# A change to a kernel

A Trainium2 kernel in Tile. Each change is traced through the code before it is run; then its result is given, and at the end why.

## The inputs

From the reference program:

~~~python
kernel_name = 'mk_decoder_postln_d1_seqx_r4_37e981'
~~~

The reference program's inputs, by name, type and shape:

~~~text
x: float32 [16, 128, 256]
ctx_512: float32 [16, 128, 128]
itok_BxS2xS_0_7: int32 [16, 128, 128]
L0_attn_W_q: float32 [512, 256]
L0_attn_W_k: float32 [512, 256]
L0_attn_W_v: float32 [256, 256]
L0_attn_W_alpha_w: float32 [512, 256]
L0_attn_W_alpha_b: float32 [512]
L0_attn_W_o: float32 [256, 256]
L0_xattn_proj_in: float32 [8, 512, 256]
L0_xattn_proj_out: float32 [8, 256, 512]
L0_ffn_w1_w: float32 [1024, 256]
L0_ffn_w1_s: float32 [1024]
L0_ffn_w2_w: float32 [1024, 256]
L0_ffn_w2_s: float32 [1024]
L0_ffn_h1_w: float32 [1024, 1024]
L0_ffn_h1_s: float32 [1024]
L0_ffn_h2_w: float32 [1024, 1024]
L0_ffn_h2_s: float32 [1024]
L0_ffn_w3_w: float32 [256, 1024]
L0_ffn_w3_s: float32 [256]
~~~

## The kernel

This version passes the check below.

~~~python
import math
from contextlib import ExitStack, contextmanager
import concourse.bass as bass
import concourse.tile as tile
from concourse import mybir
from concourse.masks import make_identity
from concourse._compat import with_exitstack
F32 = mybir.dt.float32
F32R = mybir.dt.float32r
I32 = mybir.dt.int32
AF = mybir.ActivationFunctionType
ALU = mybir.AluOpType
AX = mybir.AxisListType
PSUM = bass.MemoryType.PSUM
DRAM = bass.MemoryType.DRAM
P = 128
LN_EPS = 1e-05
LOG_EPS = 1e-08
@with_exitstack
def decoder_layer(
    ctx: ExitStack,
    tc: tile.TileContext,
    x: bass.AP,
    xT: bass.AP,
    ctxw: bass.AP,
    itok: bass.AP,
    waqkT: bass.AP,
    wvT: bass.AP,
    wab: bass.AP,
    woT: bass.AP,
    pinT: bass.AP,
    poutT: bass.AP,
    w1T: bass.AP,
    w2T: bass.AP,
    h1T: bass.AP,
    h2T: bass.AP,
    fs: bass.AP,
    w3T: bass.AP,
    w3s: bass.AP,
    out: bass.AP,
    B: int,
):
    nc = tc.nc
    NT, D = x.shape
    S = NT // B
    HD = wab.shape[0]
    H = P // B
    DH = HD // H
    E = 8
    K = ctxw.shape[1]
    DX = pinT.shape[1] // E
    F = w1T.shape[1]
    ND, NX, NF = D // P, DX // P, F // P
    BLK = 512
    NBLK = NT // BLK
    TS = P // B
    NTT = BLK // P
    BS = BLK // B
    VS = 2
    SCALE = 1.0 / math.sqrt(DH)
    WT = 1024
    const = ctx.enter_context(tc.tile_pool(name="const", bufs=1))
    w1pool = ctx.enter_context(tc.tile_pool(name="w1pool", bufs=24))
    dram = ctx.enter_context(tc.tile_pool(name="dram", bufs=1, space=DRAM))
    nc.scalar.preload_act_table_set("natural_log_exp_and_others")
    ident = const.tile([P, P], F32, name="ident")
    make_identity(nc, ident)
    nident = const.tile([P, P], F32R, name="nident")
    nc.scalar.activation(nident, ident, AF.Copy, scale=-1.0)
    ones = const.tile([P, 1], F32, name="ones")
    nc.gpsimd.memset(ones, 1.0)
    sumh = []
    for u in range(2):
        t = const.tile([P, 2 * B], F32, name=f"sumh_{u}")
        nc.gpsimd.memset(t, 0.0)
        o = t[:, u * B : (u + 1) * B]
        nc.gpsimd.memset(o, 1.0)
        nc.gpsimd.affine_select(
            out=o, in_=o, compare_op=ALU.is_ge, fill=0.0, base=0,
            pattern=[[-H, B]], channel_multiplier=1,
        )
        nc.gpsimd.affine_select(
            out=o, in_=o, compare_op=ALU.is_ge, fill=0.0, base=H - 1,
            pattern=[[H, B]], channel_multiplier=-1,
        )
        sumh.append(t)
    blk = []
    for u, v in ((0, -1.0), (2, 1.0)):
        t = const.tile([P, 32], F32, name=f"blk_{u}")
        nc.gpsimd.memset(t, 0.0)
        nc.gpsimd.memset(t[0:DH, u : u + 1], v)
        nc.gpsimd.memset(t[DH:P, u + 1 : u + 2], v)
        blk.append(t)
    pick = []
    for u in range(2):
        t = const.tile([P, 3 * H + 32], F32, name=f"pick_{u}")
        nc.gpsimd.memset(t, 0.0)
        nc.gpsimd.tensor_copy(
            t[:, 3 * H : 4 * H].rearrange("p (c h) -> p c h", h=2),
            ident.rearrange("p (c h) -> p c h", h=32)[:, :, 2 * u : 2 * u + 2],
        )
        pick.append(t)
    mhalf = const.tile([P, 1], F32, name="mhalf")
    nc.gpsimd.memset(mhalf, -0.5)
    wo_sb = const.tile([P, ND, D], F32, name="wo_sb")
    fs_sb = const.tile([P, 4, NF], F32, name="fs_sb")
    s_sb = {n: fs_sb[:, k, :] for k, n in enumerate(("w1", "w2", "h1", "h2"))}
    flag = const.tile([1, 1], I32, name="flag")
    vt_dram = [dram.tile([B, TS, D], F32, name=f"vt_{i}") for i in range(NT // P)]
    x2_dram = [dram.tile([P, D], F32, name=f"x2_{i}") for i in range(NT // P)]
    def f32(ap):
        return ap.bitcast(F32)
    def layernorm(pool, dst, r, act):
        st = pool.tile([P, 6], F32, tag="ln_st", name="ln_st", bufs=2)
        nc.vector.bn_stats(st, r)
        mv = pool.tile([P, 2], F32, tag="ln_mv", name="ln_mv", bufs=2)
        nc.vector.bn_aggr(mv, st)
        ve = pool.tile([P, 1], F32, tag="ln_ve", name="ln_ve", bufs=2)
        nc.gpsimd.tensor_scalar(ve, mv[:, 1:2], LN_EPS, 1.0, ALU.add, ALU.mult)
        rs = pool.tile([P, 1], F32, tag="ln_rs", name="ln_rs", bufs=2)
        nc.gpsimd.tensor_tensor(rs, ve, mhalf, ALU.pow)
        if act:
            nm = pool.tile([P, 1], F32, tag="ln_nm", name="ln_nm", bufs=2)
            nc.gpsimd.tensor_scalar(nm, mv[:, 0:1], rs, -1.0, ALU.mult, ALU.mult)
            nc.scalar.activation(dst, r, AF.Identity, scale=rs, bias=nm)
        else:
            nc.vector.tensor_scalar(dst, r, mv[:, 0:1], rs, ALU.subtract, ALU.mult)
    def tile_rows(i):
        return slice(i * P, (i + 1) * P)
    acc = {}
    accp = ctx.enter_context(tc.tile_pool(name="accp", bufs=8))
    def rows(i):
        return slice((i % NTT) * P, (i % NTT + 1) * P)
    def load_x2(fp, j):
        if j + 1 == NBLK:
            return [acc[j * NTT + i] for i in range(NTT)]
        x2 = fp.tile([P, NTT, D], F32, tag="x2", name=f"x2_{j}")
        for i in range(NTT):
            nc.sync.dma_start(out=x2[:, i, :], in_=x2_dram[j * NTT + i])
        return [x2[:, i, :] for i in range(NTT)]
    def last_norm(fp):
        for i in range((NBLK - 1) * NTT, NBLK * NTT):
            layernorm(fp, acc[i], acc[i], False)
    def split_transpose(ps, x2, i, hl):
        pt = ps.tile([P, ND, P], F32, tag="m", name=f"pf_{i}")
        for c in range(ND):
            nc.tensor.transpose(pt[:, c, :], x2[:, c * P : (c + 1) * P], ident)
        nc.scalar.copy(hl[0][:, :, rows(i)], pt)
        nc.vector.tensor_tensor(
            hl[1][:, :, rows(i)], pt, f32(hl[0][:, :, rows(i)]), ALU.subtract
        )
    with ExitStack() as es:
        w2pool = es.enter_context(tc.tile_pool(name="w2pool", bufs=8))
        sp = es.enter_context(tc.tile_pool(name="sp", bufs=2))
        ps_w = es.enter_context(tc.tile_pool(name="ps_w", bufs=5, space=PSUM))
        ps_y = es.enter_context(tc.tile_pool(name="ps_y", bufs=2, space=PSUM))
        ps_m = es.enter_context(tc.tile_pool(name="ps_m", bufs=1, space=PSUM))
        def big(name, dt=F32):
            return sp.tile([P, WT], dt, tag="raw", name=name, bufs=2)
        def mid(name, dt=F32):
            return sp.tile([P, BLK], dt, tag="mid", name=name, bufs=8)
        def work(name):
            return ps_w.tile([P, BLK], F32, tag="w", name=name)
        def load_split(src, pool, c, name, low, eng=None, one=False, cuts=None):
            n = src.shape[1]
            full = pool.tile([P, WT], F32R, tag="w", name=f"{name}_h")
            if one:
                lo = full[:, c * n : 2 * c * n]
            else:
                lo = pool.tile([P, WT], F32R, tag="w", name=f"{name}_l")[:, : c * n]
            raw = big(f"raw_{name}")[:, : c * n]
            raw, hi, lo = (
                t.rearrange("p (c n) -> p c n", c=c) for t in (raw, full[:, : c * n], lo)
            )
            srcv = src.rearrange("(c p) n -> p c n", p=P)
            at = 0
            for w in cuts or (n,):
                ns = slice(at, at + w)
                at += w
                (eng or nc.sync).dma_start(out=raw[:, :, ns], in_=srcv[:, :, ns])
                nc.scalar.copy(hi[:, :, ns], raw[:, :, ns])
                low.tensor_tensor(lo[:, :, ns], raw[:, :, ns], f32(hi[:, :, ns]), ALU.subtract)
            return hi, lo
        def split(raw, hi, lo, low):
            nc.scalar.copy(hi, raw)
            low.tensor_tensor(lo, raw, f32(hi), ALU.subtract)
        def pair(pool, name):
            return [
                pool.tile([P, WT], F32R, tag="w", name=f"{name}_{n}").rearrange(
                    "p (c n) -> p c n", c=ND
                )
                for n in "hl"
            ]
        xs = {0: pair(w2pool, "x0")}
        x0r = big("raw_x0").rearrange("p (c n) -> p c n", c=ND)
        xTv = xT.rearrange("(c p) n -> p c n", p=P)
        waqkv = waqkT.rearrange("(c p) (q n) -> p c q n", p=P, n=3 * P)
        wa, wq, wk = (pair(w1pool, n) for n in ("wa", "wq", "wk"))
        half = BLK // 2
        def x0_half(i):
            ns = slice(i * half, (i + 1) * half)
            nc.sync.dma_start(out=x0r[:, :, ns], in_=xTv[:, :, ns])
            split(x0r[:, :, ns], xs[0][0][:, :, ns], xs[0][1][:, :, ns], nc.vector)
        def waqk_piece(c):
            raw = f32(
                sp.tile([P, WT], F32R, tag=f"x1{'hl'[c % 2]}", name=f"raw_waqk_{c}")
            )[:, : ND * 3 * P].rearrange("p (c w n) -> p c w n", c=ND, n=P)
            nc.sync.dma_start(
                out=raw, in_=waqkv[:, :, c].rearrange("p c (w n) -> p c w n", n=P)
            )
            cs = slice(c * P, (c + 1) * P)
            for w, (t, low) in enumerate(((wa, nc.vector), (wq, nc.gpsimd), (wk, nc.vector))):
                split(raw[:, :, w], t[0][:, :, cs], t[1][:, :, cs], low)
        x0_half(0)
        waqk_piece(0)
        nc.sync.dma_start(out=fs_sb, in_=fs.rearrange("p (k f) -> p k f", f=NF))
        wab2 = mid("wab2")[0:2, :]
        nc.sync.dma_start(out=wab2, in_=wab.partition_broadcast(2))
        for c in range(1, 4):
            waqk_piece(c)
        wv = load_split(wvT, w1pool, ND, "wv", nc.gpsimd, one=True)
        x0_half(1)
        row = const.tile([2, 2], F32, name="row")
        nc.gpsimd.memset(row, 1.0)
        nc.gpsimd.affine_select(
            out=row[:, 0:1], in_=row[:, 0:1], compare_op=ALU.is_ge, fill=-1.0, base=0,
            pattern=[[0, 1]], channel_multiplier=-1,
        )
        nc.gpsimd.affine_select(
            out=row[:, 1:2], in_=row[:, 1:2], compare_op=ALU.is_ge, fill=0.0, base=-1,
            pattern=[[0, 1]], channel_multiplier=1,
        )
        wab_h = mid("wab_h", F32R)[0:2, :]
        nc.scalar.copy(wab_h, wab2)
        nc.vector.tensor_scalar(wab2, wab2, row[:, 1:2], None, ALU.mult)
        wab_t = w1pool.tile([P, WT], F32R, tag="w", name="wab_t")
        wab_s, ones2 = wab_t[0:2, :HD], wab_t[0:2, HD : HD + BLK]
        nc.vector.scalar_tensor_tensor(
            wab_s, f32(wab_h), row[:, 0:1], wab2, ALU.mult, ALU.add
        )
        nc.gpsimd.tensor_copy(ones2, ones[0:2, :].to_broadcast([2, BLK]))
        def load_rest():
            for j in range(1, NBLK):
                xs[j] = load_split(
                    xT[:, j * BLK : (j + 1) * BLK], w2pool, ND, f"x{j}", nc.gpsimd
                )
            nc.sync.dma_start(out=wo_sb, in_=woT.rearrange("(c p) o -> p c o", p=P))
        load_rest()
        pin, pout = {}, {}
        def load_expert(e, pool):
            pin[e] = load_split(
                pinT[:, e * DX : (e + 1) * DX], pool, ND, f"pin{e}", nc.gpsimd
            )
            yield
            pout[e] = load_split(
                poutT[e * DX : (e + 1) * DX, :], pool, NX, f"pout{e}", nc.gpsimd
            )
            yield
        abT = const.tile([P, 2, S], F32, name="abT")
        m = const.tile([P, S + 1], F32, name="m")
        nc.gpsimd.memset(m[:, 0:1], -1e30)
        l = const.tile([P, S + 1], F32, name="l")
        nc.gpsimd.memset(l[:, 0:1], 0.0)
        alpha = const.tile([P, S], F32, name="alpha")
        beta = const.tile([P, S], F32, name="beta")
        def passes(ps, terms, last=None, first=True):
            mm = []
            for lh, ll, rh, rl in terms:
                mm += [(lh, rh), (lh, rl), (ll, rh)]
            if last:
                mm.append(last)
            for n, (a, b) in enumerate(mm):
                nc.tensor.matmul(ps, lhsT=a, rhs=b, start=(first and n == 0), stop=(n == len(mm) - 1), skip_group_check=True)
        def project(n0, n):
            xh, xl = xs[n0 // BLK]
            cols = slice(n0 % BLK, n0 % BLK + n)
            red = ps_y.tile([P, BLK], F32, tag="y", name=f"red_{n0}")[:, :n]
            held = []
            def sums():
                for u in range(2):
                    for c, t in held:
                        nc.tensor.matmul(
                            red[32 * c : 32 * (c + 1), :], lhsT=blk[u], rhs=t[u],
                            start=(u == 0), stop=(u == 1), skip_group_check=True,
                        )
                held.clear()
            for c in range(HD // P):
                cs = slice(c * P, (c + 1) * P)
                def terms(w):
                    return [
                        (w[0][:, k, cs], w[1][:, k, cs], xh[:, k, cols], xl[:, k, cols])
                        for k in range(ND)
                    ]
                pa = work(f"pa_{n0}_{c}")[:, :n]
                passes(pa, terms(wa), (wab_s[:, cs], ones2[:, :n]))
                z = mid(f"z_{n0}_{c}")[:, :n]
                nc.scalar.activation(z, pa, AF.Abs)
                nc.scalar.activation(z, z, AF.Exp, scale=-1.0)
                nc.scalar.activation(z, z, AF.Ln, bias=1.0)
                nc.vector.scalar_tensor_tensor(z, pa, 0.0, z, ALU.max, ALU.add)
                yield
                pq = work(f"pq_{n0}_{c}")[:, :n]
                passes(pq, terms(wq))
                q = mid(f"q_{n0}_{c}")[:, :n]
                nc.scalar.activation(q, pq, AF.Copy, scale=SCALE)
                pk = work(f"pk_{n0}_{c}")[:, :n]
                passes(pk, terms(wk))
                nc.vector.tensor_tensor(q, pk, q, ALU.mult)
                held.append((c, (z, q)))
                if c % 2 == 1:
                    sums()
                yield
            for i in range(n0 // P, (n0 + n) // P):
                ts = slice(i * P - n0 // BLK * BLK, (i + 1) * P - n0 // BLK * BLK)
                pv = work(f"pv_{i}")[:, :D]
                passes(
                    pv,
                    [(xh[:, k, ts], xl[:, k, ts], wv[0][:, k], wv[1][:, k]) for k in range(ND)],
                )
                sv = sp.tile([P, D], F32, tag="sv", name=f"sv_{i}", bufs=2)
                nc.vector.tensor_scalar(sv, pv, 0.0, 0.5, ALU.is_ge, ALU.subtract)
                nc.vector.scalar_tensor_tensor(sv, sv, 2.0 * LOG_EPS, pv, ALU.mult, ALU.add)
                nc.sync.dma_start(out=vt_dram[i].rearrange("b t d -> t b d"), in_=sv)
                if i % 2:
                    yield
            rs = mid(f"rs_{n0}")[:, :n]
            nc.scalar.copy(rs, red)
            rv = rs.rearrange("p (t b) -> p b t", b=B)
            nt = n // B
            pab = ps_m.tile([P, 2, nt], F32, tag="m", name=f"pab_{n0}")
            for u in range(2):
                for q in range(4):
                    for g in range(4):
                        nc.tensor.matmul(
                            pab[32 * g : 32 * (g + 1), u, :],
                            lhsT=pick[u][:, (3 - q) * H : (3 - q) * H + 32],
                            rhs=rv[:, 4 * g + q, :],
                            start=(q == 0), stop=(q == 3), skip_group_check=True,
                        )
            nc.scalar.copy(abT[:, :, n0 // B : n0 // B + nt], pab)
            coefficients(n0 // B, nt)
            yield
        def coefficients(t0, nt):
            c = slice(t0, t0 + nt)
            n = slice(t0 + 1, t0 + nt + 1)
            a, b = abT[:, 0, c], abT[:, 1, c]
            nc.vector.tensor_tensor_scan(
                m[:, n], a, b, m[:, t0 : t0 + 1], ALU.add, ALU.max
            )
            g = sp.tile([P, nt], F32, tag="cg", name=f"g_{t0}")
            nc.vector.tensor_tensor(g, a, m[:, c], ALU.add)
            nc.vector.tensor_tensor(g, g, m[:, n], ALU.subtract)
            nc.scalar.activation(g, g, AF.Exp)
            eb = sp.tile([P, nt], F32, tag="ce", name=f"eb_{t0}")
            nc.vector.tensor_tensor(eb, b, m[:, n], ALU.subtract)
            nc.scalar.activation(eb, eb, AF.Exp)
            nc.vector.tensor_tensor_scan(
                l[:, n], g, eb, l[:, t0 : t0 + 1], ALU.mult, ALU.add
            )
            rl = sp.tile([P, nt], F32, tag="cr", name=f"rl_{t0}")
            nc.vector.reciprocal(rl, l[:, n])
            nc.vector.tensor_tensor(beta[:, c], eb, rl, ALU.mult)
            nc.vector.tensor_tensor(g, g, l[:, c], ALU.mult)
            nc.vector.tensor_tensor(alpha[:, c], g, rl, ALU.mult)
        gates, x1s, mark, dmark = {}, {}, {}, {}
        def load_gates(j):
            gates[j] = sp.tile([P, E, NTT], F32, tag="gate", name=f"gate_{j}")
            for i in range(NTT):
                ts = slice((j * NTT + i) * P, (j * NTT + i + 1) * P)
                wt = sp.tile([P, K], F32, tag="wt", name=f"wt_{j}_{i}")
                nc.sync.dma_start(out=wt, in_=ctxw[ts, :])
                en = sp.tile([P, K], I32, tag="en", name=f"en_{j}_{i}")
                nc.sync.dma_start(out=en, in_=itok[ts, :])
                mk = sp.tile([P, K], F32, tag="mk", name=f"mk_{j}_{i}", bufs=2)
                for e in range(E):
                    nc.vector.scalar_tensor_tensor(
                        mk, en, float(e), wt, ALU.is_equal, ALU.mult,
                        accum_out=gates[j][:, e, i : i + 1],
                    )
        def attention_out(i, py):
            j = i // NTT
            ys = sp.tile([P, D], F32, tag="ys", name=f"ys_{i}", bufs=1)
            nc.scalar.copy(ys, py)
            pyT = ps_m.tile([P, ND, P], F32, tag="m", name=f"pyT_{i}")
            for c in range(ND):
                nc.tensor.transpose(pyT[:, c, :], ys[:, c * P : (c + 1) * P], ident)
            yT = sp.tile([P, ND, P], F32, tag="yT", name=f"yT_{i}", bufs=1)
            nc.scalar.copy(yT, pyT)
            po = ps_m.tile([P, D], F32, tag="m", name=f"po_{i}")
            for c in range(ND):
                nc.tensor.matmul(
                    po, lhsT=yT[:, c, :], rhs=wo_sb[:, c, :],
                    start=(c == 0), stop=(c == ND - 1),
                )
            x1 = acc[i]
            nc.vector.tensor_tensor(x1, po, x1, ALU.add)
            layernorm(sp, x1, x1, True)
            if i % NTT == 0:
                x1s[j] = [
                    sp.tile([P, ND, BLK], F32R, tag=f"x1{n}", name=f"x1{n}_{j}") for n in "hl"
                ]
            pt = ps_m.tile([P, ND, P], F32, tag="m", name=f"pt_{i}")
            for c in range(ND):
                nc.tensor.transpose(pt[:, c, :], x1[:, c * P : (c + 1) * P], ident)
            cs = slice((i % NTT) * P, (i % NTT + 1) * P)
            nc.scalar.copy(x1s[j][0][:, :, cs], pt)
            nc.vector.tensor_tensor(x1s[j][1][:, :, cs], pt, f32(x1s[j][0][:, :, cs]), ALU.subtract)
        def scan():
            y = py = v = None
            for t in range(S):
                i, s = t // TS, t % TS
                if t % VS == 0:
                    vb = sp.tile([P, VS * D], F32, tag="v", name=f"v_{t}", bufs=3)
                    nc.sync.dma_start(
                        out=vb,
                        in_=vt_dram[i][:, s : s + VS, :]
                        .rearrange("b t d -> b (t d)")
                        .unsqueeze(1)
                        .to_broadcast([B, H, VS * D]),
                    )
                    v = vb.rearrange("p (t d) -> p t d", d=D)
                if s == 0:
                    acc[i] = accp.tile([P, D], F32, tag="acc", name=f"acc_{i}")
                    nc.sync.dma_start(out=acc[i], in_=x[tile_rows(i), :])
                    py = ps_y.tile([P, D], F32, tag="y", name=f"py_{i}")
                if t % 4 == 0:
                    ys = []
                vt = v[:, t % VS, :]
                yn = sp.tile([P, D], F32, tag="y", name=f"y_{t}", bufs=5)
                if t == 0:
                    nc.scalar.activation(yn, vt, AF.Copy, scale=beta[:, t : t + 1])
                else:
                    p = sp.tile([P, D], F32, tag="p", name=f"p_{t}", bufs=2)
                    if t < 8:
                        nc.gpsimd.tensor_scalar(p, vt, beta[:, t : t + 1], None, ALU.mult)
                    else:
                        nc.scalar.activation(p, vt, AF.Copy, scale=beta[:, t : t + 1])
                    pe = sp.tile([P, D], F32, tag="pe", name=f"pe_{t}", bufs=1)
                    nc.scalar.activation(pe, p, AF.Abs)
                    u = sp.tile([P, D], F32, tag="u", name=f"u_{t}", bufs=1)
                    mark[t] = nc.scalar.activation(u, y, AF.Abs, scale=alpha[:, t : t + 1]).ins
                    sm = sp.tile([P, D], F32, tag="sm", name=f"sm_{t}", bufs=1)
                    nc.vector.scalar_tensor_tensor(
                        sm, y, alpha[:, t : t + 1], p, ALU.mult, ALU.add
                    )
                    nc.vector.tensor_tensor(u, u, pe, ALU.max)
                    nc.vector.scalar_tensor_tensor(
                        u.bitcast(I32), sm.bitcast(I32), -(2**31), u.bitcast(I32),
                        ALU.bitwise_and, ALU.bitwise_or,
                    )
                    dmark[t] = nc.vector.scalar_tensor_tensor(
                        yn, u, LOG_EPS, sm, ALU.mult, ALU.add
                    ).ins
                y = yn
                ys.append(y)
                if t % 4 == 3:
                    u = s // 4
                    for g in (3, 0, 1, 2):
                        nc.tensor.matmul(
                            py[32 * g : 32 * (g + 1), :], lhsT=sumh[u], rhs=ys[g],
                            start=(u == 0), stop=(u == 1), skip_group_check=True,
                        )
                if s == TS - 1:
                    attention_out(i, py)
                yield
        h = {}
        ffn = {}
        def up(n0, n, e, c, by_array):
            j = n0 // BLK
            ts = slice(n0 % BLK, n0 % BLK + n)
            z = work(f"z_{n0}_{e}_{c}")
            if n0 + BLK == NT and (e * NX + c) % 5 == 4:
                rh, rl = (
                    sp.tile([P, BLK], F32R, tag="v", name=f"r{q}_{n0}_{e}_{c}", bufs=3)
                    for q in "hl"
                )
            else:
                rh = mid(f"rh_{n0}_{e}_{c}", F32R)
                rl = mid(f"rl_{n0}_{e}_{c}", F32R)
            for q in range(BLK // n):
                cs = slice((c + q) * P, (c + q + 1) * P)
                qs = slice(q * n, (q + 1) * n)
                passes(
                    z[:, qs],
                    [
                        (pin[e][0][:, k, cs], pin[e][1][:, k, cs], x1s[j][0][:, k, ts], x1s[j][1][:, k, ts])
                        for k in range(ND)
                    ],
                    first=(q == 0),
                )
                h[n0, e, c + q] = (rh[:, qs], rl[:, qs])
            if by_array:
                nc.scalar.activation(rh, z, AF.Relu, scale=1.0 - 2.0**-12)
                nc.tensor.matmul(
                    z, lhsT=nident, rhs=rh, start=False, stop=True, skip_group_check=True
                )
                nc.scalar.activation(rl, z, AF.Relu)
            else:
                nc.scalar.activation(rh, z, AF.Relu)
                nc.vector.scalar_tensor_tensor(rl, z, 0.0, f32(rh), ALU.max, ALU.subtract)
        def down(n0, e, i2):
            o = work(f"o_{n0}_{e}_{i2}").rearrange("p (i d) -> p i d", d=D)
            for q in range(2):
                cs = slice((2 * i2 + q) * P, (2 * i2 + q + 1) * P)
                passes(
                    o[:, q],
                    [
                        (h[n0, e, c][0][:, cs], h[n0, e, c][1][:, cs], pout[e][0][:, c], pout[e][1][:, c])
                        for c in range(NX)
                    ],
                )
            for q in range(2):
                i = n0 // P + 2 * i2 + q
                nc.vector.scalar_tensor_tensor(
                    acc[i], o[:, q], gates[i // NTT][:, e, i % NTT : i % NTT + 1], acc[i],
                    ALU.mult, ALU.add,
                )
        def experts(n0, n, arr):
            r = BLK // n
            for e in range(E + 1):
                for c in range(0, NX, r):
                    if e < E:
                        while e not in pout:
                            next(loads)
                        up(n0, n, e, c, (c in arr))
                    yield e
                    if e > 0 and c < n // 256:
                        down(n0, e - 1, c)
        def second_norm(n0, n):
            for i in range(n0 // P, (n0 + n) // P):
                layernorm(sp, acc[i], acc[i], True)
                nc.sync.dma_start(out=x2_dram[i], in_=acc[i])
        chunks = []
        for n, w, c in (("w1", w1T, 1), ("w2", w2T, 1), ("h1", h1T, 1), ("h2", h2T, 1), ("w3", w3T, 4)):
            for g in range(w.shape[0] // (c * P)):
                chunks.append((n, w[g * c * P : (g + 1) * c * P, :], c))
        bad = const.tile([P, 2 * len(chunks)], F32, name="bad")
        def load_ffn(k):
            n, w, c = chunks[k]
            raw = big(f"fraw_{k}")
            nc.sync.dma_start(
                out=raw.rearrange("p (c n) -> p c n", c=c),
                in_=w.rearrange("(c p) n -> p c n", p=P),
            )
            t = w1pool.tile([P, WT], F32R, tag="w", name=f"ffn_{k}")
            for q in range(2):
                qs = slice(q * BLK, (q + 1) * BLK)
                nc.scalar.copy(t[:, qs], raw[:, qs])
                nc.vector.scalar_tensor_tensor(
                    raw[:, qs], raw[:, qs], 0.0, f32(t[:, qs]), ALU.bypass, ALU.not_equal,
                    accum_out=bad[:, 2 * k + q : 2 * k + q + 1],
                )
            ffn.setdefault(n, []).append(t)
        for _ in project(0, half):
            pass
        rest = [project(half, half)] + [project(j * BLK, BLK) for j in range(1, NBLK)]
        rest = (s for r in rest for s in r)
        parts = (8 + 1 + 1) + (NBLK - 1) * (8 + 2 + 1)
        steps = scan()
        done = dict(steps=0, parts=0)
        loads = (s for e in range(E) for s in load_expert(e, w1pool if e < 6 else w2pool))
        @contextmanager
        def after(t):
            if t < 1:
                yield
            else:
                with tc.issue_after(mark[t]), tc.issue_after(dmark[t]):
                    yield
        def steps_to(n):
            while done["steps"] < min(n, S):
                next(steps)
                done["steps"] += 1
        def parts_to(n):
            while done["parts"] < min(n, parts):
                with after(done["steps"] - 1):
                    next(rest)
                done["parts"] += 1
                if done["parts"] == parts:
                    for _ in rest:
                        pass
        for t in range(BS // 2):
            parts_to(7 + 2 * t)
            steps_to(t + 1)
            if t >= 4 and t % 2 == 0:
                with after(t):
                    next(loads)
            if t == 0:
                load_gates(0)
                load_gates(1)
        first = done["parts"]
        for k, e in enumerate(experts(0, half, ())):
            parts_to(parts if e == 3 else first + 0.7 * (k + 1))
            if e == 3:
                for _ in loads:
                    pass
            steps_to(BS // 2 + 2.5 * (k + 1))
        second_norm(0, half)
        steps_to(BS)
        first = done["steps"]
        for k, e in enumerate(experts(half, half, (0, 2))):
            steps_to(min(2 * BS, first + 1.7 * (k + 1)))
        second_norm(half, half)
        for j in range(1, NBLK - 1):
            steps_to((j + 1) * BS)
            with after((j + 1) * BS - 1):
                load_gates(j + 1)
            first = done["steps"]
            for k, e in enumerate(experts(j * BLK, BLK, (3,))):
                steps_to(min((j + 2) * BS, first + 1.7 * (k + 1)))
            second_norm(j * BLK, BLK)
        steps_to(S)
        x2T0 = []
        nffn = 0
        for e in experts((NBLK - 1) * BLK, BLK, ()):
            if e == 0:
                continue
            if nffn < len(chunks):
                load_ffn(nffn)
                nffn += 1
            elif not x2T0:
                x2T0 = [
                    w1pool.tile([P, WT], F32R, tag="w", name=f"x2{n}_0").rearrange(
                        "p (c n) -> p c n", c=ND
                    )
                    for n in "hl"
                ]
                for i in range(NTT):
                    xi = sp.tile([P, D], F32, tag="sv", name=f"x2r_{i}", bufs=2)
                    nc.sync.dma_start(out=xi, in_=x2_dram[i])
                    split_transpose(ps_m, xi, i, x2T0)
        tot = sp.tile([P, 1], F32, tag="tot", name="tot", bufs=1)
        nc.vector.tensor_reduce(tot, bad, AX.X, ALU.add)
        pf = ps_m.tile([1, 1], F32, tag="m", name="pf")
        nc.tensor.matmul(pf, lhsT=ones, rhs=tot, start=True, stop=True)
        nc.vector.tensor_scalar(flag, pf, 1.0, None, ALU.min)
    def load_w3s(fp):
        t = fp.tile([P, D], F32, tag="w3s", name="w3s_sb", bufs=1)
        nc.sync.dma_start(out=t, in_=w3s.partition_broadcast(P))
        return t
    def finish(fp, pr, w3s_sb, x2, i):
        r = fp.tile([P, D], F32, tag="r", name=f"fr_{i}")
        nc.vector.tensor_tensor(r, pr, w3s_sb, ALU.mult)
        y = x2[i % NTT]
        nc.vector.tensor_tensor(y, r, y, ALU.add)
        layernorm(fp, y, y, False)
        nc.sync.dma_start(out=out[tile_rows(i), :], in_=y)
    def feed_forward():
        with tc.tile_pool(name="fp", bufs=2) as fp, tc.tile_pool(
            name="ps_f", bufs=5, space=PSUM
        ) as ps_f, tc.tile_pool(name="ps_r", bufs=2, space=PSUM) as ps_r, tc.tile_pool(
            name="ps_t", bufs=1, space=PSUM
        ) as ps_t:
            def transposed(j):
                x2 = load_x2(fp, j)
                if j == 0:
                    return x2, [[t[:, c, :] for c in range(ND)] for t in x2T0]
                hl = [
                    fp.tile([P, ND, BLK], F32R, tag=f"x2{n}", name=f"x2{n}_{j}", bufs=1)
                    for n in "hl"
                ]
                for i in range(NTT):
                    split_transpose(ps_t, x2[i], i, hl)
                return x2, [[t[:, c, :] for c in range(ND)] for t in hl]
            def product(w, src, o, name):
                ps = ps_f.tile([P, BLK], F32, tag="f", name=name)
                nk = len(src[0])
                for c in range(nk):
                    for n in range(2):
                        nc.tensor.matmul(
                            ps, lhsT=w[c][:, o * P : (o + 1) * P], rhs=src[n][c],
                            start=(c == 0 and n == 0), stop=(c == nk - 1 and n == 1),
                        )
                return ps
            def split(full, name):
                t = fp.tile([P, 2, BLK], F32R, tag="act", name=name, bufs=17)
                nc.scalar.copy(t[:, 0, :], full)
                nc.vector.tensor_tensor(t[:, 1, :], full, f32(t[:, 0, :]), ALU.subtract)
                return t
            w3 = [t.rearrange("p (c n) -> p c n", n=D)[:, c, :] for t in ffn["w3"] for c in range(4)]
            w3s_sb = load_w3s(fp)
            x2, src = transposed(0)
            nxt = None
            last_norm(fp)
            for j in range(NBLK):
                ts = []
                for o in range(NF):
                    p1 = product(ffn["w1"], src, o, f"p1_{j}_{o}")
                    p2 = product(ffn["w2"], src, o, f"p2_{j}_{o}")
                    sg = fp.tile([P, BLK], F32, tag="sg", name=f"sg_{j}_{o}")
                    nc.scalar.activation(sg, p1, AF.Silu, scale=s_sb["w1"][:, o : o + 1])
                    nc.vector.scalar_tensor_tensor(
                        sg, p2, s_sb["w2"][:, o : o + 1], sg, ALU.mult, ALU.mult
                    )
                    ts.append(split(sg, f"hA_{j}_{o}"))
                old = x2
                for n in ("h1", "h2"):
                    if n == "h2" and j + 1 < NBLK:
                        x2, nxt = transposed(j + 1)
                    src = [[t[:, q, :] for t in ts] for q in range(2)]
                    ts = []
                    for o in range(NF):
                        ps = product(ffn[n], src, o, f"p_{n}_{j}_{o}")
                        ge = fp.tile([P, BLK], F32, tag="ge", name=f"ge_{n}_{j}_{o}")
                        nc.scalar.activation(ge, ps, AF.Gelu, scale=s_sb[n][:, o : o + 1])
                        ts.append(split(ge, f"{n}_{j}_{o}"))
                src = nxt
                for i in range(NTT):
                    pr = ps_r.tile([P, D], F32, tag="r", name=f"pr_{j}_{i}")
                    for c in range(NF):
                        for q in range(2):
                            nc.tensor.matmul(
                                pr, lhsT=ts[c][:, q, rows(i)], rhs=w3[c],
                                start=(c == 0 and q == 0), stop=(c == NF - 1 and q == 1),
                            )
                    finish(fp, pr, w3s_sb, old, j * NTT + i)
    def feed_forward_any():
        with tc.tile_pool(name="gp", bufs=2) as fp, tc.tile_pool(
            name="gs_f", bufs=2, space=PSUM
        ) as ps_f, tc.tile_pool(name="gs_r", bufs=2, space=PSUM) as ps_r, tc.tile_pool(
            name="gs_t", bufs=2, space=PSUM
        ) as ps_t:
            w3s_sb = load_w3s(fp)
            last_norm(fp)
            w3 = fp.tile([P, NF, D], F32, name="gw3", bufs=1)
            nc.sync.dma_start(out=w3, in_=w3T.rearrange("(c p) o -> p c o", p=P))
            def product(w, nk, src, o, name):
                wt = fp.tile([P, nk, P], F32, tag=f"wt{nk}", name=f"w_{name}")
                nc.sync.dma_start(
                    out=wt,
                    in_=w[:, o * P : (o + 1) * P].rearrange("(c p) o -> p c o", p=P),
                )
                ps = ps_f.tile([P, BLK], F32, tag="f", name=name)
                for c in range(nk):
                    nc.tensor.matmul(
                        ps, lhsT=wt[:, c, :], rhs=src[:, c, :],
                        start=(c == 0), stop=(c == nk - 1),
                    )
                return ps
            for j in range(NBLK):
                x2 = load_x2(fp, j)
                x2T = fp.tile([P, ND, BLK], F32, tag="x2T", name=f"gx2T_{j}", bufs=1)
                for i in range(NTT):
                    pt = ps_t.tile([P, ND, P], F32, tag="t", name=f"gpt_{j}_{i}")
                    for c in range(ND):
                        nc.tensor.transpose(pt[:, c, :], x2[i][:, c * P : (c + 1) * P], ident)
                    nc.vector.tensor_copy(x2T[:, :, rows(i)], pt)
                src = fp.tile([P, NF, BLK], F32, tag="hh", name=f"gA_{j}", bufs=3)
                for o in range(NF):
                    p1 = product(w1T, ND, x2T, o, f"g1_{j}_{o}")
                    p2 = product(w2T, ND, x2T, o, f"g2_{j}_{o}")
                    sg = fp.tile([P, BLK], F32, tag="sg", name=f"gsg_{j}_{o}")
                    nc.scalar.activation(sg, p1, AF.Silu, scale=s_sb["w1"][:, o : o + 1])
                    nc.vector.scalar_tensor_tensor(
                        src[:, o, :], p2, s_sb["w2"][:, o : o + 1], sg, ALU.mult, ALU.mult
                    )
                for n, w in (("h1", h1T), ("h2", h2T)):
                    dst = fp.tile([P, NF, BLK], F32, tag="hh", name=f"g{n}_{j}", bufs=3)
                    for o in range(NF):
                        ps = product(w, NF, src, o, f"gp_{n}_{j}_{o}")
                        nc.scalar.activation(
                            dst[:, o, :], ps, AF.Gelu, scale=s_sb[n][:, o : o + 1]
                        )
                    src = dst
                for i in range(NTT):
                    pr = ps_r.tile([P, D], F32, tag="r", name=f"gr_{j}_{i}")
                    for c in range(NF):
                        nc.tensor.matmul(
                            pr, lhsT=src[:, c, rows(i)], rhs=w3[:, c, :],
                            start=(c == 0), stop=(c == NF - 1),
                        )
                    finish(fp, pr, w3s_sb, x2, j * NTT + i)
    inexact = nc.values_load(flag[0:1, 0:1], min_val=0, max_val=1)
    with tc.If(inexact == 0) as cmp:
        feed_forward()
    with cmp.Else():
        feed_forward_any()
def kernel(**inputs):
    import numpy as np
    import concourse.bacc as bacc
    from concourse.bass_utils import run_bass_kernel_spmd
    a = {k: np.asarray(v) for k, v in inputs.items()}
    x = a["x"]
    B, S, D = x.shape
    pin, pout = a["L0_xattn_proj_in"], a["L0_xattn_proj_out"]
    K = a["ctx_512"].shape[1]
    def rows(v):
        return v.reshape(S // 8, 2, 4, B, -1).transpose(0, 2, 1, 3, 4).reshape(S * B, -1)
    def per_partition(s):
        return s.reshape(-1, P).T
    laid = {
        "x": rows(x.transpose(1, 0, 2)),
        "xT": x.transpose(2, 1, 0).reshape(D, S * B),
        "ctxw": rows(a["ctx_512"].transpose(2, 0, 1)),
        "itok": rows(a["itok_BxS2xS_0_7"].transpose(2, 0, 1)),
        "waqkT": np.stack(
            [a[f"L0_attn_W_{n}"].T.reshape(D, -1, P) for n in ("alpha_w", "q", "k")], axis=2
        ).reshape(D, -1),
        "wvT": a["L0_attn_W_v"].T,
        "wab": a["L0_attn_W_alpha_b"].reshape(-1),
        "woT": a["L0_attn_W_o"].T,
        "pinT": pin.transpose(2, 0, 1).reshape(pin.shape[2], -1),
        "poutT": pout.transpose(0, 2, 1).reshape(-1, pout.shape[1]),
        "w1T": a["L0_ffn_w1_w"].T,
        "w2T": a["L0_ffn_w2_w"].T,
        "h1T": a["L0_ffn_h1_w"].T,
        "h2T": a["L0_ffn_h2_w"].T,
        "fs": np.concatenate(
            [per_partition(a[f"L0_ffn_{n}_s"]) for n in ("w1", "w2", "h1", "h2")], axis=1
        ),
        "w3T": a["L0_ffn_w3_w"].T,
        "w3s": a["L0_ffn_w3_s"].reshape(-1),
    }
    nc = bacc.Bacc("TRN2", target_bir_lowering=False, num_devices=1)
    arrays, args = {}, {}
    for name, v in laid.items():
        v = np.ascontiguousarray(v)
        arrays[f"in_{name}_dram"] = v
        args[name] = nc.dram_tensor(
            f"in_{name}_dram", v.shape, mybir.dt.from_np(v.dtype), kind="ExternalInput"
        ).ap()
    args["out"] = nc.dram_tensor("out_0_dram", (S * B, D), F32, kind="ExternalOutput").ap()
    with tile.TileContext(nc, schedule_with_timeline_sim=True) as tc:
        decoder_layer(tc, B=B, **args)
    r = run_bass_kernel_spmd(nc, [arrays], core_ids=[0])
    y = np.asarray(r.results[0]["out_0_dram"]).reshape(S // 8, 4, 2, B, D)
    return y.transpose(3, 0, 2, 1, 4).reshape(B, S, D)
~~~

## The check

Each version is built for the chip and then run in the instruction-level simulator with its race detector on. The run must end, and the outputs must be finite and agree with the reference within bounds. A version can fail by a data race, a semaphore race, a deadlock, NaN or inf, wrong values, a read of memory that it has not written, or a refusal by the build. The simulator fills memory that was never written with NaN and refuses most reads of bytes that still belong to an earlier tile. Tile gives a tile its slot at its first write; tiles of one tag take their slots in the order in which the code first writes them, while other ready work may be reordered; a deadlock over slots is found when the kernel is built.

## Change 1, to the kernel above

~~~diff
--- before.py
+++ after.py
@@ -367,9 +367,9 @@
             gates[j] = sp.tile([P, E, NTT], F32, tag="gate", name=f"gate_{j}")
             for i in range(NTT):
                 ts = slice((j * NTT + i) * P, (j * NTT + i + 1) * P)
-                wt = sp.tile([P, K], F32, tag="wt", name=f"wt_{j}_{i}")
+                wt = sp.tile([P, K], F32, tag="wt", bufs=1, name=f"wt_{j}_{i}")
                 nc.sync.dma_start(out=wt, in_=ctxw[ts, :])
-                en = sp.tile([P, K], I32, tag="en", name=f"en_{j}_{i}")
+                en = sp.tile([P, K], I32, tag="en", bufs=1, name=f"en_{j}_{i}")
                 nc.sync.dma_start(out=en, in_=itok[ts, :])
                 mk = sp.tile([P, K], F32, tag="mk", name=f"mk_{j}_{i}", bufs=2)
                 for e in range(E):
@@ -410,7 +410,7 @@
             for t in range(S):
                 i, s = t // TS, t % TS
                 if t % VS == 0:
-                    vb = sp.tile([P, VS * D], F32, tag="v", name=f"v_{t}", bufs=3)
+                    vb = sp.tile([P, VS * D], F32, tag="v", name=f"v_{t}", bufs=2)
                     nc.sync.dma_start(
                         out=vb,
                         in_=vt_dram[i][:, s : s + VS, :]
@@ -471,7 +471,7 @@
             z = work(f"z_{n0}_{e}_{c}")
             if n0 + BLK == NT and (e * NX + c) % 5 == 4:
                 rh, rl = (
-                    sp.tile([P, BLK], F32R, tag="v", name=f"r{q}_{n0}_{e}_{c}", bufs=3)
+                    sp.tile([P, BLK], F32R, tag="v", name=f"r{q}_{n0}_{e}_{c}", bufs=2)
                     for q in "hl"
                 )
             else:
@@ -819,7 +819,7 @@
             f"in_{name}_dram", v.shape, mybir.dt.from_np(v.dtype), kind="ExternalInput"
         ).ap()
     args["out"] = nc.dram_tensor("out_0_dram", (S * B, D), F32, kind="ExternalOutput").ap()
-    with tile.TileContext(nc, schedule_with_timeline_sim=True) as tc:
+    with tile.TileContext(nc, schedule_with_timeline_sim=True, auto_bufs=True) as tc:
         decoder_layer(tc, B=B, **args)
     r = run_bass_kernel_spmd(nc, [arrays], core_ids=[0])
     y = np.asarray(r.results[0]["out_0_dram"]).reshape(S // 8, 4, 2, B, D)
~~~

### Trace

1. Hunks, in order.
- `load_gates`: `wt` and `en` get `bufs=1`. The pool default `bufs=2` of `sp` applied before. Tags "wt" and "en"; `mk` keeps two.
- `scan`: `vb`, tag "v", goes from 3 slots to 2.
- `up`: the generator making `rh`, `rl` on tag "v" goes from 3 to 2, matching `scan`.
- `TileContext(...)` gains `auto_bufs=True`. No shape, index or semaphore is written by hand.

2. Sizes follow from the code. `project` yields eight times in its c loop (the 8 in `parts`), so HD/P = 4 and HD = 512. `blk` splits the partitions at DH and P, giving DH = 64, H = 8, B = 16, TS = 8, BS = 32. `x2T0` reshapes WT = 1024 with c=ND beside BLK = 512, so ND = 2 and D = 256. The `arr` value `(3,)` and the 1024-wide `pout` tiles agree with NX = 4. A "v" tile is 2·256·4 = 2048 bytes in `scan` and 512·4 = 2048 bytes in `up`, so one tag size serves both.

3. `wt`, `en` with one slot. Trip i=0: two DMAs write them, then eight `scalar_tensor_tensor` calls read `en` and `wt` into `mk`, with `accum_out=gates[j][:, e, i : i + 1]`. Trip i=1: its DMA must wait for e=7 of trip 0. Can those eight reads need trip 1? They need only the two loads, `mk` and the gate tile. Trip 3 repeats this, and `load_gates(1)` starts after trip 3 of block 0. The release precedes the next write in code, so there is only a loss of overlap. Tile generates the wait, so no race arises.

4. `vb` with two slots. v_0 serves t=0,1; v_2 serves t=2,3; v_4 takes v_0's slot. Readers are `p` (GpSimd for t<8, ScalarE after) or `yn` at t=0, through `vt = v[:, t % VS, :]`. Does step 0 or 1 depend on v_4? `yn` at step 1 needs `p`, `y`, `alpha`, `beta`, all earlier. At t=32, v_32 takes v_28's slot, read last at t=29. At the last load, t=S-2, the slot comes from t=S-6, whose readers end at S-5. Each wait points backward. The Python name `v` is never read after two steps, so no stale handle is used.

5. A held DMA on the sync queue could sit in front of another DMA that its release needs. The release needs steps t-4 and t-3, whose data come from `vt_dram[i]` and `coefficients` produced before them in code. `parts_to(7 + 2 * t)` runs ahead of `steps_to(t + 1)`, and `after` ties parts only to marks of steps already traced. No backward wait closes a cycle.

6. Tag "v" in `up`: the last block uses it where `(e * NX + c) % 5 == 4`, that is indices 4 (e1,c0), 9 (e2,c1), 14 (e3,c2), 19 (e4,c3), 24 (e6,c0), 29 (e7,c1). Index 4 takes both slots after the scan is finished by `steps_to(S)`. Its last readers are `down(n0, 1, 0)` and `down(n0, 1, 1)`.

7. Index 9 is the hard place: `up(2,1)` stands in code before `down(1,1)`, yet its `rh` and `rl` need the slots which `down(1,1)` releases. Is that a deadlock? `experts((NBLK - 1) * BLK, BLK, ())` gives `by_array` False, so no matmul reads `rh` inside `up`. TensorE can fill z, then run `down(1,1)` on h[1,0..3], all from the previous expert. Its `o` needs a "w" slot: five exist, z(2,1) holds one, and o(1,1) takes the slot released five tiles earlier, from z(1,2), ahead of the blockage. The waiting ScalarE and VectorE writes are not inputs of `down(1,1)`. Its VectorE update of `acc` is not needed for the matmul reads that release the slots. With three slots `rl` already waited this way; now `rh` waits too. Not a cycle.

8. Index 14 follows `down(2,1)`, which comes after up(3,1); 19 follows `down(3,1)`; 24 follows `down(4,1)`. Index 29 repeats index 9, with `down(6,1)` after `up(7,1)`. The `load_ffn` copies queued between them are not inputs of any `down`.

9. `auto_bufs=True` is a builder option whose code is not printed. Whether it raises counts or changes PSUM counts cannot be read here, and the Trainium skill does not say. Explicit counts shrink, so the printed request for space falls by 2048 bytes plus one `wt` and one `en` per partition. In this kernel values cannot change through buffer counts alone.

10. Weighing: no fault found in the printed lines. The riskiest access is the `rh` write at index 9, closed by `by_array` being False and by `down(1,1)` reading only the previous expert's tiles. A pass is forecast; a refusal or slot deadlock through the unseen option remains.

Verdict before the run: it passes the check (chance of passing: 68 in 100).

### Result

The version passed the check.

## Why change 1 passed

A near version was refused by the build:

~~~text
AssertionError: In a pool, same tags must have the same bufs, align_bytes and offset, but bufs 3 != 2 or align_bytes 32 != 32 or offset None != None for v
  line 614, in decoder_layer: for e in experts((NBLK - 1) * BLK, BLK, ()):
  line 525, in experts: up(n0, n, e, c, (c in arr))
  line 473, in up: rh, rl = (
  line 474, in <genexpr>: sp.tile([P, BLK], F32R, tag="v", name=f"r{q}_{n0}_{e}_{c}", bufs=3)
~~~

From that version to this one:

~~~diff
--- before.py
+++ after.py
@@ -472,5 +472,5 @@
             if n0 + BLK == NT and (e * NX + c) % 5 == 4:
                 rh, rl = (
-                    sp.tile([P, BLK], F32R, tag="v", name=f"r{q}_{n0}_{e}_{c}", bufs=3)
+                    sp.tile([P, BLK], F32R, tag="v", name=f"r{q}_{n0}_{e}_{c}", bufs=2)
                     for q in "hl"
                 )
~~~

The easiest place to break was tag "v" of pool `sp`, which two sites share. `scan` now asks for `name=f"v_{t}", bufs=2`, and `up` asks for `name=f"r{q}_{n0}_{e}_{c}", bufs=2`. The message gives the rule: tiles of one tag in a pool must have the same bufs, align_bytes and offset. The near version kept `bufs=3` in `up`. Its build stopped at that generator with "bufs 3 != 2", align_bytes and offset being equal. The `up` hunk is the line that keeps this version legal.

Two slots also suffice by the code. `v_4` reuses the slot of `v_0`, whose readers are steps 0 and 1. In the last block, `up` at e=2, c=1 needs both slots that `down` of expert 1 still reads. That block passes `()` as `arr`, so no matmul inside `up` reads `rh`, and the pending `down` reads only expert 1's tiles. TensorE can therefore release them. `wt` and `en` each have one allocating site, and the eight reads of a trip need only the two loads, `mk` and the gate tile, not the next trip's write, so one slot costs only overlap. What `auto_bufs=True` does inside the builder is not printed; the run shows only that this version passed the check with it.

On a chip. No chip run of this version is shown, and a pass in the simulator leaves that open.

The trace in hindsight. The forecast was right. Step 7 decided the slot question, and its recount holds: the five "w" tiles before o(1,1) are z(1,2), z(1,3), z(2,0), o(1,0) and z(2,1). Steps 4, 6 and 8 also recount correctly, with index 29 the last on tag "v". The gap is the builder's equal-bufs rule: step 1 wrote "matching `scan`" but no step tested what a mismatch would do, which is where the near version failed. Step 9 rested on the unseen option `auto_bufs`; the pass settles step 10's doubt about refusal or slot deadlock for this build, not what the option does.

To carry over. When a change alters `bufs` on a tag, find every `tile()` call with that tag in the pool and check that the counts agree, then check that each reused slot is released without needing the waiting write.
